# Splitting the final tile's second-layernorm inverse square root between the Vector and Pool engines

A Trainium2 kernel in raw Bass, reviewed for correctness before it was run.

## The reference

~~~python
import numpy as np
import jax
import jax.numpy as jnp
def _softmax(x, axis=-1):
    return jax.nn.softmax(x, axis=axis)
def _gelu(x):
    return jax.nn.gelu(x, approximate=True)
def _silu(x):
    return jax.nn.silu(x)
def _sigmoid(x):
    return jax.nn.sigmoid(x)
def _layernorm(x, axis=-1, eps=1e-05):
    m = jnp.mean(x, axis=axis, keepdims=True)
    v = jnp.var(x, axis=axis, keepdims=True)
    return (x - m) / jnp.sqrt(v + eps)
def _scatter_add(tgt, idx, src, axis=0):
    return tgt.at[idx].add(src)
def _segment_sum(src, seg, n):
    return jax.ops.segment_sum(src, seg, n)
kernel_name = 'mk_seq_postln_d1_jaxref_r4_e854fa'
def setup_inputs(seed: int=0):
    np.random.seed(seed)
    _w = jnp.asarray
    def _L0_attn_setup():
        import jax, jax.numpy as jnp
        import numpy as np
        B, S, D = (2, 512, 256)
        H = 16
        HD = D // H
        def _rope_tables(seq_len, head_dim, dtype):
            pos = jnp.arange(seq_len, dtype=dtype)
            inv = jnp.power(10000.0, -2.0 * jnp.arange(head_dim // 2, dtype=dtype) / head_dim)
            ang = pos[:, None] * inv[None, :]
            cos_pos = jnp.repeat(jnp.cos(ang), 2, axis=-1)
            sin_pos = jnp.repeat(jnp.sin(ang), 2, axis=-1)
            return (cos_pos, sin_pos)
        def _rotate_half_interleaved(x):
            x2 = jnp.stack([-x[..., 1::2], x[..., 0::2]], axis=-1)
            return x2.reshape(x.shape)
        key = jax.random.key(seed)
        ks = jax.random.split(key, 4)
        scale = 1.0 / np.sqrt(D)
        return {'hidden_states': jax.random.normal(ks[0], (B, S, D), jnp.float32), 'Wq': jax.random.normal(ks[1], (D, D), jnp.float32) * scale, 'bq': jnp.zeros((D,), jnp.float32), 'Wk': jax.random.normal(ks[2], (D, D), jnp.float32) * scale, 'bk': jnp.zeros((D,), jnp.float32), 'Wv': jax.random.normal(ks[3], (D, D), jnp.float32) * scale, 'bv': jnp.zeros((D,), jnp.float32)}
    _L0_attn_in = _L0_attn_setup()
    def _L0_ffn_setup():
        import jax, jax.numpy as jnp
        import numpy as np
        DIM = 256
        def _reference_tuple_inner(x, W_r, W_k, W_v, mu_r, mu_k):
            B, T, C = x.shape
            x_prev = jnp.concatenate([jnp.zeros((B, 1, C), x.dtype), x[:, :-1, :]], axis=1)
            xr = mu_r * x + (1.0 - mu_r) * x_prev
            xk = mu_k * x + (1.0 - mu_k) * x_prev
            r = jax.nn.sigmoid(jnp.einsum('btc,dc->btd', xr, W_r))
            k = jnp.einsum('btc,dc->btd', xk, W_k)
            k_act = jnp.square(jax.nn.relu(k))
            out = r * jnp.einsum('btc,dc->btd', k_act, W_v)
            new_state = x[:, -1, :]
            return (out, new_state)
        key = jax.random.key(seed)
        ks = jax.random.split(key, 6)
        B, T, C = (8, 512, DIM)
        x = jax.random.normal(ks[0], (B, T, C), dtype=jnp.float32)
        s = 1.0 / np.sqrt(C)
        W_r = jax.random.uniform(ks[1], (C, C), jnp.float32, -s, s)
        W_k = jax.random.uniform(ks[2], (C, C), jnp.float32, -s, s)
        W_v = jax.random.uniform(ks[3], (C, C), jnp.float32, -s, s)
        mu_r = jax.random.uniform(ks[4], (C,), jnp.float32)
        mu_k = jax.random.uniform(ks[5], (C,), jnp.float32)
        return {'x': x, 'W_r': W_r, 'W_k': W_k, 'W_v': W_v, 'mu_r': mu_r, 'mu_k': mu_k}
    _L0_ffn_in = _L0_ffn_setup()
    _d = {'L0_attn_hidden_states': _L0_attn_in['hidden_states'], 'L0_attn_Wq': _L0_attn_in['Wq'], 'L0_attn_bq': _L0_attn_in['bq'], 'L0_attn_Wk': _L0_attn_in['Wk'], 'L0_attn_bk': _L0_attn_in['bk'], 'L0_attn_Wv': _L0_attn_in['Wv'], 'L0_attn_bv': _L0_attn_in['bv'], 'L0_ffn_W_r': _L0_ffn_in['W_r'], 'L0_ffn_W_k': _L0_ffn_in['W_k'], 'L0_ffn_W_v': _L0_ffn_in['W_v'], 'L0_ffn_mu_r': _L0_ffn_in['mu_r'], 'L0_ffn_mu_k': _L0_ffn_in['mu_k']}
    _x0 = _d['L0_attn_hidden_states']
    _d['L0_attn_hidden_states'] = jax.random.normal(jax.random.fold_in(jax.random.key(seed), 1), (2, 2048, 256), dtype=_x0.dtype)
    del _x0
    return _d
def reference(L0_attn_hidden_states, L0_attn_Wq, L0_attn_bq, L0_attn_Wk, L0_attn_bk, L0_attn_Wv, L0_attn_bv, L0_ffn_W_r, L0_ffn_W_k, L0_ffn_W_v, L0_ffn_mu_r, L0_ffn_mu_k):
    def _L0_attn_ref(hidden_states, Wq, bq, Wk, bk, Wv, bv):
        import jax, jax.numpy as jnp
        import numpy as np
        B, S, D = (2, 512, 256)
        H = 16
        HD = D // H
        def _rope_tables(seq_len, head_dim, dtype):
            pos = jnp.arange(seq_len, dtype=dtype)
            inv = jnp.power(10000.0, -2.0 * jnp.arange(head_dim // 2, dtype=dtype) / head_dim)
            ang = pos[:, None] * inv[None, :]
            cos_pos = jnp.repeat(jnp.cos(ang), 2, axis=-1)
            sin_pos = jnp.repeat(jnp.sin(ang), 2, axis=-1)
            return (cos_pos, sin_pos)
        def _rotate_half_interleaved(x):
            x2 = jnp.stack([-x[..., 1::2], x[..., 0::2]], axis=-1)
            return x2.reshape(x.shape)
        b, s, d = hidden_states.shape
        q = hidden_states @ Wq + bq
        k = hidden_states @ Wk + bk
        v = hidden_states @ Wv + bv
        q = q.reshape(b, s, H, HD).transpose(0, 2, 1, 3)
        k = k.reshape(b, s, H, HD).transpose(0, 2, 1, 3)
        v = v.reshape(b, s, H, HD).transpose(0, 2, 1, 3)
        cos_pos, sin_pos = _rope_tables(s, HD, hidden_states.dtype)
        q = q * cos_pos + _rotate_half_interleaved(q) * sin_pos
        k = k * cos_pos + _rotate_half_interleaved(k) * sin_pos
        scores = jnp.einsum('bhqd,bhkd->bhqk', q, k) / jnp.sqrt(jnp.asarray(HD, hidden_states.dtype))
        probs = jax.nn.softmax(scores, axis=-1)
        ctx = jnp.einsum('bhqk,bhkd->bhqd', probs, v)
        ctx = ctx.transpose(0, 2, 1, 3).reshape(b, s, d)
        return ctx
    def _L0_ffn_ref(x, W_r, W_k, W_v, mu_r, mu_k):
        import jax, jax.numpy as jnp
        import numpy as np
        DIM = 256
        def _reference_tuple_inner(x, W_r, W_k, W_v, mu_r, mu_k):
            B, T, C = x.shape
            x_prev = jnp.concatenate([jnp.zeros((B, 1, C), x.dtype), x[:, :-1, :]], axis=1)
            xr = mu_r * x + (1.0 - mu_r) * x_prev
            xk = mu_k * x + (1.0 - mu_k) * x_prev
            r = jax.nn.sigmoid(jnp.einsum('btc,dc->btd', xr, W_r))
            k = jnp.einsum('btc,dc->btd', xk, W_k)
            k_act = jnp.square(jax.nn.relu(k))
            out = r * jnp.einsum('btc,dc->btd', k_act, W_v)
            new_state = x[:, -1, :]
            return (out, new_state)
        return _reference_tuple_inner(x, W_r, W_k, W_v, mu_r, mu_k)[0]
    x = L0_attn_hidden_states
    x = _layernorm(x + _L0_attn_ref(x, L0_attn_Wq, L0_attn_bq, L0_attn_Wk, L0_attn_bk, L0_attn_Wv, L0_attn_bv), axis=-1)
    x = _layernorm(x + _L0_ffn_ref(x, L0_ffn_W_r, L0_ffn_W_k, L0_ffn_W_v, L0_ffn_mu_r, L0_ffn_mu_k), axis=-1)
    return x
_drawn_inputs = setup_inputs
def setup_inputs(seed=0):
    import zlib
    import numpy as np
    out = dict(_drawn_inputs(seed))
    spreads = {'L0_attn_bq': (0.0, 0.8), 'L0_attn_bk': (0.0, 0.8), 'L0_attn_bv': (0.0, 0.1)}
    factors = {'L0_ffn_W_r': 3.17, 'L0_ffn_mu_r': 6.415}
    for name, (base, spread) in spreads.items():
        noise = np.random.default_rng([zlib.crc32(name.encode()), seed]).standard_normal(out[name].shape)
        drawn = base * np.exp(spread * noise) if base else spread * noise
        out[name] = jnp.asarray(drawn.astype(out[name].dtype))
    for name, factor in factors.items():
        out[name] = (out[name] * factor).astype(out[name].dtype)
    return out
~~~

## The kernel before

This version passed the check below.

Parts that the change does not touch are left out, as marked.

~~~python
import itertools
from contextlib import ExitStack
import numpy as np
import concourse.bass as bass
from concourse import mybir
F32 = mybir.dt.float32
BF16 = mybir.dt.bfloat16
ALU = mybir.AluOpType
ACT = mybir.ActivationFunctionType
AX = mybir.AxisListType
BATCH, SEQ, DIM = 2, 2048, 256
HEADS, HEAD_DIM = 16, 16
PAIRS = HEAD_DIM // 2
P = 128
CHUNKS = DIM // P
TOK = 512
HALF = SEQ // 2
BLOCKS = SEQ // TOK
TILES = SEQ // P
TPB = TOK // P
ALL_HEADS = BATCH * HEADS
LAST = ALL_HEADS - 1
A_GROUPS = BATCH * BLOCKS
PARTS = 3
BAND_GROUPS = [(a, PARTS - a) for a in range(PARTS)]
LOADS = 2 * PARTS
ROWS = sum(reps for _, reps in BAND_GROUPS) * HEAD_DIM
ROWS_M = ROWS + PARTS
VCOLS = 32
SCALE = float(HEAD_DIM) ** -0.5
EPS = 1e-5
DMA = 16
QUAD = 4
QUADS = ALL_HEADS // QUAD
QUAD_ROWS = QUAD * HEAD_DIM
QUAD_STEPS = 6
STACKS = 4
STAGES = 8
UNITS = TILES * BLOCKS
SCORE_BANKS = 3
PV_CREDIT = 2
RING_CREDIT = 2
MAX_UNITS = 2 * TILES
LEAD = 3
EARLY = 2 * LEAD
NEG_CYCLE = TILES - LEAD + 1
CTX_BUFS = 2
R_AHEAD = 2
FLIPS = 4 * 4
POOL_BLOCKS = 2
RECIP_CYCLE = 4
STAT_HEAD, STAT_CYCLE, AGGR_CYCLE = HEADS + 1, 7, 9
FLIP_HEAD, FLIP_CYCLES = HEADS + 8, (6, 10)
MIXED_BUFS = 3
GATE_BUFS = 3
POOL_OUT = BLOCKS
END = A_GROUPS - 1
LATE_TURNS = range(BLOCKS + 1, A_GROUPS)
POOL_LATE = range(BLOCKS + 2, A_GROUPS)
LATE = TPB - 2
def projections():
    for b in range(BATCH):
        first = b * QUADS // BATCH
        yield from (("qk", first, n) for n in range(BLOCKS))
        if b == 0:
            yield from (("v", b, n) for n in range(TILES // 2))
        yield from (("qk", g, n) for g in range(first + 1, first + QUADS // BATCH) for n in range(BLOCKS))
        if b > 0:
            yield from (("v", b, n) for n in range(TILES // 2))
WORK = list(projections())
EARLY_V = BLOCKS + TILES // 2
BEFORE_MAXIMA = EARLY_V + 1
FIRST_ORDER = [0, BLOCKS, 1, BLOCKS + 1, 2, 3]
PLACE = {n: place for place, n in enumerate([*FIRST_ORDER, *range(len(FIRST_ORDER), len(WORK))])}
STORED = {(g, n): s for s, (g, n) in enumerate((g, n) for kind, g, n in WORK if kind == "qk" and g > 0)}
# ... lines 76 to 98 left out
OPENING = [("max", 0, u) for u in range(MAX_UNITS)] + [("cut", 0, 0)]
OPENING += [("max", 1, 0), ("max", 1, 1), ("neg", 0, 0)] + [("max", 1, u) for u in range(2, EARLY)]
HELD_BACK = (("max", 0, MAX_UNITS - 1), ("max", 1, 1), ("max", 1, 2), ("max", 1, 3), ("max", 1, 4))
def ring_len(ops):
    return sum(kind in ("max", "neg") for kind, _, _ in ops)
RING_BASE = [ring_len(OPENING)]
FIRST_NEG_READ = ring_len(OPENING[:OPENING.index(("neg", 0, 0)) + 1])
for _h in range(ALL_HEADS):
    RING_BASE.append(RING_BASE[_h] + sum(ring_len(_ops) for _ops in period_ops(_h)))
RING_TOTAL = RING_BASE[ALL_HEADS]
# ... lines 109 to 116 left out
def build(nc, x_tok, x_ch, w_first, w_qk, b_qk, w_v, b_v, w_rkv, mu, cos_t, sin_t, ident, ident_h, out):
    raw_d = nc.dram_tensor("qk_raw", (QUADS, P, SEQ), F32, kind="Internal").ap()
    turned_d = nc.dram_tensor("y_turned_late", (A_GROUPS, CHUNKS * P, TOK), F32, kind="Internal").ap()
    with ExitStack() as ctx:
        def sb(name, shape, dt=F32):
            return ctx.enter_context(nc.sbuf_tensor(name, shape, dt))
        def pb(name, shape):
            return ctx.enter_context(nc.psum_tensor(name, shape, F32))
        def sem(name):
            return ctx.enter_context(nc.semaphore(name))
        v_all = sb("v_all", [P, ALL_HEADS, TILES, HEAD_DIM])
        xz = sb("xz", [P, BATCH * TILES * DIM])
        q_stack = sb("q_stack", [P, STACKS, SEQ], BF16)
        k_stack = sb("k_stack", [P, STACKS, SEQ], BF16)
# ... lines 131 to 135 left out
        id16 = sb("id16", [P, P], BF16)
        w_qk_s = sb("w_qk_s", [P, CHUNKS, QUADS // BATCH * P])
        w_v_s = sb("w_v_s", [P, CHUNKS, DIM])
        b_qk_s = sb("b_qk_s", [P, QUADS // BATCH + 1])
        b_v_s = sb("b_v_s", [P, DIM])
        w_rkv_s = sb("w_rkv_s", [P, 3, CHUNKS, DIM])
# ... lines 142 to 150 left out
        eps_s = sb("eps_s", [P, TILES])
        minus_half = sb("minus_half", [P, TILES])
        recip = sb("recip", [P, CTX_BUFS, TILES])
        stats = sb("stats", [P, BATCH * TILES, 6])
        moments = sb("moments", [P, BATCH * TILES, 2])
        rstd = sb("rstd", [P, BATCH * TILES])
        rstd2 = sb("rstd2", [P, BATCH * TILES])
        shift = sb("shift", [P, (A_GROUPS - POOL_OUT) * TPB])
        x_s = xz[:, :].rearrange("p (b c t) -> p b c t", b=BATCH, c=CHUNKS)
        z_all = xz[:, :].rearrange("p (t b d) -> p t b d", b=BATCH, d=DIM)
        stage = probs[:, :, :, :].rearrange("p g j t -> p (g j) t")
        cuts = rope[:, 0:3 * SEQ].bitcast(BF16).rearrange("p (b a t) -> p b a t", b=2, a=PARTS)
# ... lines 163 to 194 left out
        turn_ps = ring_ps[0]
        r_ps = [ring_ps[n != 1] for n in range(A_GROUPS)]
        final = item(LAST, TILES - 1, BLOCKS - 1)
        key_ps = [tuple(score_ps[(final - back) % SCORE_BANKS][:, :] for back in (2, 1)) for _ in range(A_GROUPS)]
        key_ps[END - 1] = tuple(ring_halves[0:2])
        last_value_ps = (score_ps[final % SCORE_BANKS], ring_halves[0], ring_halves[1], pv_ps)
        value_ps = (score_ps[final % SCORE_BANKS], pv_ps)
        x_in = [sem(f"x_in{i}") for i in range(A_GROUPS)]
        w_first_in = sem("w_first_in")
        b_first_in = sem("b_first_in")
# ... lines 205 to 243 left out
        stat_step = sem("stat_step")
        moments_ready = sem("moments_ready")
        eps_added = sem("eps_added")
        rstd_ready = sem("rstd_ready")
        rstd2_ready = sem("rstd2_ready")
        y_pool_ready = sem("y_pool_ready")
        flip_ready = sem("flip_ready")
# ... lines 251 to 282 left out
        def block_of(n):
            return slice(n * TOK, (n + 1) * TOK)
        def z_tile(tile):
            return z_all[:, tile % TILES, tile // TILES, :]
        def z_block(n):
            t = n % BLOCKS * TPB
            return z_all[:, t:t + TPB, n // BLOCKS, :]
        @block.sync
        def _(sp):
# ... lines 292 to 295 left out
            def load_part(h, part, t):
                buf, side, row = h % STACKS, h // QUAD % 2, h % QUAD * HEAD_DIM
                q = cuts[row:row + HEAD_DIM, side, :, t]
                k = cuts[QUAD_ROWS + row:QUAD_ROWS + row + HEAD_DIM, side, :, t]
                first = 0
                for a, reps in BAND_GROUPS:
                    rows = slice(first * HEAD_DIM, (first + reps) * HEAD_DIM)
                    first += reps
                    if a == part:
                        sp.dma_start(q_stack[rows, buf, t], q[:, a:a + 1, :].broadcast_to([HEAD_DIM, reps, t.stop - t.start]))\
# ... lines 306 to 356 left out
            for i in range(2):
                for part, signal in enumerate((high_ready, mid_ready, low_ready)):
                    sp.wait_ge(signal, 2 * (i + 1))
                    for _ in load_part(0, part, half_of(i)):
                        pass
            for n in range(BLOCKS, A_GROUPS):
                load_x(n)
            others = (x for h in range(1, QUAD) for x in load_stacks(h))
            for n, (kind, g, t) in enumerate(WORK):
                if kind == "qk" and g > 0:
                    store_raw(n)
                    for _ in range(2):
                        next(others, None)
                    if (g, t) == (1, BLOCKS - 1):
                        load_raw(1)
            load_neg(0)
            sp.wait_ge(evacuated, len(WORK) - BLOCKS)
            for b in range(BATCH):
                sp.dma_start(z_all[:, :, b, :], x_tok[b * SEQ:(b + 1) * SEQ, :].rearrange("(t p) d -> p t d", p=P))\
                    .then_inc(x_tok_in, DMA)
# ... lines 377 to 411 left out
            out_t = out.rearrange("(t p) d -> p t d", p=P)
            for g in range(A_GROUPS - 1):
                if g < POOL_OUT:
                    sp.wait_ge(out_ready, g + 1)
                else:
                    sp.wait_ge(act_out, (g - POOL_OUT + 1) * TPB)
                sp.dma_start(out_t[:, g * TPB:(g + 1) * TPB, :], z_block(g))\
                    .then_inc(out_done, DMA)
            for q in range(LATE, TPB):
                sp.wait_ge(last_ready, q - LATE + 1)
                sp.dma_start(out_t[:, END * TPB + q, :], z_block(END)[:, q]).then_inc(out_done, DMA)
            sp.wait_ge(out_done, DMA * (END + 1 + TPB - LATE))
        @block.tensor
        def _(pe):
            pe.sem_inc(pv_done, PV_CREDIT)
            def project(n):
# ... lines 428 to 433 left out
                if kind == "qk":
                    b, t = a * BATCH // QUADS, i * TOK
                    m = a % (QUADS // BATCH) * P
                    if n == 0:
                        pe.wait_ge(w_first_in, DMA)
# ... lines 439 to 461 left out
            def maximum(k, h, unit):
                pe.wait_ge(ring_freed, k + 1)
                buf, qt, lo = h % STACKS, unit // 2, unit % 2 * 2 * TOK
                if unit == 0:
                    pe.wait_ge(stack_in[buf], stacked(h))
                for c in range(2):
                    for g in range(0, P, VCOLS):
                        mm = pe.matmul(ring_ps[k % 2][g:g + VCOLS, c * TOK:(c + 1) * TOK],
                                       q_stack[0:ROWS, buf, qt * P + g:qt * P + g + VCOLS],
                                       k_stack[0:ROWS, buf, lo + c * TOK:lo + (c + 1) * TOK], start=True, stop=True)
                    if c:
                        mm.then_inc(ring_filled, 1)
# ... lines 474 to 523 left out
            def period(h):
                k = RING_BASE[h]
                pe.wait_ge(neg_in[h % STACKS], (h // STACKS + 1) * DMA)
                for kt, ops in enumerate(period_ops(h)):
                    work = ring_ops(ops, k)
                    k += ring_len(ops)
                    for j in range(BLOCKS):
# ... lines 531 to 543 left out
                        if j == 1:
                            for _ in range(2):
                                next(work, None)
                        if j == BLOCKS - 2:
                            pv_before(h, kt)
# ... lines 549 to 553 left out
                    if h == LAST and kt > 0:
                        next(first_r, None)
                if h == LAST:
                    for _ in first_r:
# ... lines 558 to 639 left out
        def _(act):
            act.dma_start(w_qk_s[:, :, 0:P], w_first).then_inc(w_first_in, DMA)
            act.wait_ge(b_first_in, DMA)
            def take(n):
# ... lines 644 to 649 left out
                else:
                    q = a % (QUADS // BATCH)
                    s = STORED[a, i]
                    after(act, stage_out[s % STAGES], s // STAGES * DMA)
# ... lines 654 to 738 left out
            def finish_tiles(n, count):
                act.wait_ge(shift_ready, n - POOL_OUT + 1)
                first, column = n * TPB, (n - POOL_OUT) * TPB
                for q in range(count):
                    act.activation(z_tile(first + q), z_tile(first + q), ACT.Identity,
                                   bias=shift[:, column + q:column + q + 1],
                                   scale=rstd2[:, first + q:first + q + 1]).then_inc(act_out, 1)
            act.wait_ge(c_small, 1)
            act.wait_ge(ones_set, 2)
            for n in range(R_AHEAD):
                sigmoid(n)
            take_key(0)
            for n in range(A_GROUPS - 1):
                if BLOCKS <= n + R_AHEAD + 1 < A_GROUPS:
                    take_turned(n + R_AHEAD + 1)
                if n + R_AHEAD < END:
# ... lines 755 to 760 left out
            finish_tiles(END - 1, TPB)
            finish_tiles(END, LATE)
            act.wait_ge(act_out, (END - POOL_OUT) * TPB + LATE)
            act.dma_start(out.rearrange("(t p) d -> p t d", p=P)[:, END * TPB:END * TPB + LATE, :], z_block(END)[:, 0:LATE])\
                .then_inc(out_done, DMA)
        @block.gpsimd
        def _(pool):
            pool.memset(k_stack[ROWS:ROWS_M, :, :], 1.0).then_inc(ones_set, 1)
            pool.wait_ge(ones_set, 1)
            pool.memset(zeros[:, :], 0.0)
            pool.memset(eps_s[:, :], EPS)
            pool.memset(minus_half[:, :], -0.5)
            pool.memset(v_aug[:, :, :, HEAD_DIM + 1:VCOLS], 0.0)
            pool.memset(v_aug[:, :, :, HEAD_DIM:HEAD_DIM + 1], 1.0).then_inc(ones_set, 1)
            pool.wait_ge(ones_set, 2)
            def lay_v(h):
# ... lines 777 to 779 left out
                pool.tensor_tensor(v_aug[:, h % 2, :, 0:HEAD_DIM], v_all[:, h],
                                   b_v_s[:, d:d + HEAD_DIM].unsqueeze(1).broadcast_to([P, TILES, HEAD_DIM]), ALU.add)\
                    .then_inc(v_aug_ready, 1)
            def cut_maxima(h):
                pool.wait_ge(neg_ready, h + 1)
                pool.tensor_tensor(neg_cuts[:, 0, :], neg_max[:, :], zeros[:, :], ALU.add).then_inc(neg_step, 1)
                pool.wait_ge(neg_step, h * 3 + 1)
                pool.tensor_tensor(neg_rest[:, :], neg_max[:, :], neg_cuts[:, 0, :], ALU.subtract).then_inc(neg_step, 1)
                pool.wait_ge(neg_step, h * 3 + 2)
                pool.tensor_tensor(neg_cuts[:, 1, :], neg_rest[:, :], zeros[:, :], ALU.add).then_inc(neg_step, 1)
                pool.wait_ge(neg_step, h * 3 + 3)
                pool.tensor_tensor(neg_cuts[:, 2, :], neg_rest[:, :], neg_cuts[:, 1, :], ALU.subtract)\
                    .then_inc(neg_cut, 1)
            def add_context(h):
# ... lines 794 to 799 left out
                z = z_heads[:, :, h, :]
                pool.tensor_tensor(z, z, ctx_part[:, :, :], ALU.add).then_inc(z_ready, 1)
            def turn_quad(g):
                pool.wait_ge(raw_in, 3 * g * DMA)
                pool.tensor_tensor(raw, raw, cos_s, ALU.mult).then_inc(quad_step, 1)
                pool.tensor_tensor(swapped, swapped, sin_s, ALU.mult).then_inc(quad_step, 1)
            def cut_quad_high(g):
                base = (g - 1) * QUAD_STEPS
                pool.wait_ge(quad_step, base + 2)
                pool.tensor_tensor(raw, raw, swapped, ALU.add).then_inc(quad_step, 1)
                if g > 1:
                    for b in range(STACKS):
                        pool.wait_ge(stack_in[b], stacked((g - 2) * QUAD + b))
                pool.wait_ge(quad_step, base + 3)
                pool.tensor_copy(cuts[:, g % 2, 0, :], raw).then_inc(quad_step, 1)
            def cut_quad_mid(g):
                base = (g - 1) * QUAD_STEPS
                pool.wait_ge(quad_step, base + 4)
                pool.tensor_tensor(raw, raw, cuts[:, g % 2, 0, :], ALU.subtract).then_inc(quad_step, 1)
                pool.wait_ge(quad_step, base + 5)
                pool.tensor_copy(cuts[:, g % 2, 1, :], raw).then_inc(quad_step, 1)
            def cut_quad_low(g):
                pool.wait_ge(quad_step, g * QUAD_STEPS)
                pool.tensor_tensor(cuts[:, g % 2, 2, :], raw, cuts[:, g % 2, 1, :], ALU.subtract).then_inc(quad_ready, 1)
            eps_count = [0]
            def inverse(dst, lo, hi, count, signal):
                pool.wait_ge(moments_ready, count)
                pool.tensor_tensor(dst[:, lo:hi], moments[:, lo:hi, 1], eps_s[:, 0:hi - lo], ALU.add).then_inc(eps_added, 1)
                eps_count[0] += 1
                pool.wait_ge(eps_added, eps_count[0])
                pool.tensor_tensor(dst[:, lo:hi], dst[:, lo:hi], minus_half[:, 0:hi - lo], ALU.pow).then_inc(signal, 1)
            def normalise(n, signal):
                pool.wait_ge(rstd_ready, n + 1)
                for q in range(TPB):
                    tile = n * TPB + q
                    ins = pool.tensor_scalar(y_blk[n][:, q, :], z_tile(tile), moments[:, tile, 0:1],
                                             rstd[:, tile:tile + 1], ALU.subtract, ALU.mult)
                ins.then_inc(signal, 1)
            pool.wait_ge(b_v_in, DMA)
            pool.wait_ge(evacuated, EARLY_V - BLOCKS)
            lay_v(0)
            lay_v(1)
            for tables in tables_in:
                pool.wait_ge(tables, 2 * DMA)
            turn_quad(1)
            cut_quad_high(1)
            cut_quad_mid(1)
            cut_quad_low(1)
            cut_maxima(0)
            pool.wait_ge(evacuated, len(WORK) - BLOCKS)
            pool.wait_ge(x_tok_in, BATCH * DMA)
            z_heads = z_all.rearrange("p t b (h d) -> p t (b h) d", d=HEAD_DIM)
            cut_maxima(1)
            for h in range(ALL_HEADS - 2):
                lay_v(h + 2)
                g = 2 + h // QUAD
                if g < QUADS:
                    if h % QUAD == 0:
                        turn_quad(g)
                    if h % QUAD == 1:
                        cut_quad_high(g)
                    if h % QUAD == 2:
                        cut_quad_mid(g)
                    if h % QUAD == 3:
                        cut_quad_low(g)
                add_context(h)
                for n in range(POOL_BLOCKS):
                    if h == STAT_HEAD + (n + 1) * TPB - 1:
                        inverse(rstd, n * TPB, (n + 1) * TPB, (n + 1) * TPB, rstd_ready)
                        normalise(n, y_pool_ready)
                if h + 2 < LAST:
                    cut_maxima(h + 2)
            add_context(LAST - 1)
            for n in range(POOL_BLOCKS, BLOCKS):
                inverse(rstd, n * TPB, (n + 1) * TPB, (n + 1) * TPB, rstd_ready)
            add_context(LAST)
            for n in range(BLOCKS, A_GROUPS):
                inverse(rstd, n * TPB, (n + 1) * TPB, (n + 1) * TPB, rstd_ready)
                if n in POOL_LATE:
                    normalise(n, y_pool_late)
            def invert_out(lo, hi):
                inverse(rstd2, lo, hi, BATCH * TILES + hi, rstd2_ready)
            for n in range(POOL_OUT):
                invert_out(n * TPB, (n + 1) * TPB)
                pool.wait_ge(rstd2_ready, n + 1)
                for tile in range(n * TPB, (n + 1) * TPB):
                    ins = pool.tensor_scalar(z_tile(tile), z_tile(tile), moments[:, tile, 0:1],
                                             rstd2[:, tile:tile + 1], ALU.subtract, ALU.mult)
                ins.then_inc(out_ready, 1)
            for n in range(POOL_OUT, END):
                invert_out(n * TPB, (n + 1) * TPB)
            for q in range(TPB - 1):
                pool.wait_ge(gated_ready, 2 * END + q + 1)
                pool.tensor_tensor(z_tile(END * TPB + q), gated[:, q], y_blk[END][:, q], ALU.add).then_inc(last_added, 1)
            for lo, hi in ((0, LATE), (LATE, 3), (3, 4)):
                invert_out(END * TPB + lo, END * TPB + hi)
        @block.vector
        def _(dve):
            def turn_block(n):
                t, bank = block_of(n), banks[n]
                dve.wait_ge(projected, PLACE[n] + 1)
                dve.stream_shuffle(swapped[:, t], bank, [lane ^ 1 for lane in range(32)]).then_inc(swap_ready, 1)
                if n == 0:
                    dve.wait_ge(b_first_in, DMA)
                dve.wait_ge(tables_in[n], 2 * DMA)
                dve.scalar_tensor_tensor(raw[:, t], bank, b_qk_s[:, 0:1], cos_s[:, t], ALU.add, ALU.mult)\
                    .then_inc(quad0_taken, 1)
                dve.wait_ge(swap_ready, n + 1)
                dve.scalar_tensor_tensor(swapped[:, t], swapped[:, t], b_qk_s[:, QUADS // BATCH:], sin_s[:, t],
                                         ALU.add, ALU.mult).then_inc(products, 1)
                dve.wait_ge(quad0_taken, n + 1)
                dve.wait_ge(products, n + 1)
                dve.tensor_tensor(raw[:, t], raw[:, t], swapped[:, t], ALU.add).then_inc(rot_ready, 1)
            def cut_rest(n):
                t = block_of(n)
                dve.wait_ge(high_ready, n + 1)
                dve.tensor_tensor(raw[:, t], raw[:, t], cuts[:, 0, 0, t], ALU.subtract).then_inc(rest_ready, 1)
            def cut_low(n):
                t = block_of(n)
                dve.wait_ge(mid_ready, n + 1)
                dve.tensor_tensor(cuts[:, 0, 2, t], raw[:, t], cuts[:, 0, 1, t], ALU.subtract).then_inc(low_ready, 1)
            dve.sem_inc(ring_freed, RING_CREDIT)
            turn_block(0)
            turn_block(1)
            cut_rest(0)
            turn_block(2)
            cut_rest(1)
            cut_low(0)
            cut_low(1)
            turn_block(3)
            cut_rest(2)
            cut_rest(3)
            cut_low(2)
            cut_low(3)
            def ring_reads(ops, k):
                for kind, h, unit in ops:
                    if kind == "cut":
                        dve.wait_ge(ring_freed, RING_CREDIT + k)
                        dve.tensor_reduce(neg_max[:, :], tile_max[:, h % 2], AX.X, ALU.max, negate=True)\
                            .then_inc(neg_ready, 1)
                        if h == LAST:
                            cut_last()
                    elif kind == "turn":
                        turn_context(h)
                    elif kind == "recip":
                        invert_sums(h)
                    elif kind == "stat":
                        dve.wait_ge(z_ready, HEADS)
                        dve.bn_stats(stats[:, h, :], z_tile(h)).then_inc(stat_step, 1)
                    elif kind == "aggr":
                        dve.wait_ge(stat_step, h + 1)
                        dve.bn_aggr(moments[:, h, :], stats[:, h, :]).then_inc(moments_ready, 1)
                    elif kind == "flip":
                        if h % TPB == 0:
                            dve.wait_ge(y_pool_ready, h // TPB + 1)
                            dve.wait_ge(quad_ready, QUADS - 1)
                        flip(h // TPB, h % TPB)
                    else:
                        slot = ring_ps[k % 2]
                        dve.wait_ge(ring_filled, k + 1)
                        k += 1
                        if kind == "max":
                            if unit == 0:
                                after(dve, neg_ready, h - 1)
                            dve.reduce_max(tile_max[:, h % 2, unit // 2, unit % 2:unit % 2 + 1], slot[:, :], AX.X)\
                                .then_inc(ring_freed, 1)
                        else:
                            dve.tensor_copy(neg_rows[0:PARTS * TILES, :], slot[0:PARTS * TILES, 0:P])\
                                .then_inc(ring_freed, 1)
            def cut_last():
                dve.wait_ge(neg_ready, LAST + 1)
                dve.wait_ge(neg_cut, LAST)
                dve.tensor_tensor(neg_cuts[:, 0, :], neg_max[:, :], zeros[:, :], ALU.add).then_inc(neg_step, 1)
                dve.wait_ge(neg_step, LAST * 3 + 1)
                dve.tensor_tensor(neg_rest[:, :], neg_max[:, :], neg_cuts[:, 0, :], ALU.subtract).then_inc(neg_step, 1)
                dve.wait_ge(neg_step, LAST * 3 + 2)
                dve.tensor_tensor(neg_cuts[:, 1, :], neg_rest[:, :], zeros[:, :], ALU.add).then_inc(neg_step, 1)
                dve.wait_ge(neg_step, LAST * 3 + 3)
                dve.tensor_tensor(neg_cuts[:, 2, :], neg_rest[:, :], neg_cuts[:, 1, :], ALU.subtract)\
                    .then_inc(neg_cut, 1)
            def turn_context(h):
                dve.wait_ge(pv_done, PV_CREDIT + (h + 1) * TILES)
                after(dve, ctx_ready, h - CTX_BUFS + 1)
                dve.transpose(ctx_turn[:, h % CTX_BUFS].rearrange("p c v -> p (c v)"), pv_ps[:, :]).then_inc(pv_turned, 1)
            def invert_sums(h):
                dve.wait_ge(pv_turned, h + 1)
                dve.reciprocal(recip[:, h % CTX_BUFS], ctx_turn[:, h % CTX_BUFS, :, HEAD_DIM]).then_inc(recip_ready, 1)
            stat_count = [POOL_BLOCKS * TPB]
            def tile_stats(tiles):
                base = stat_count[0]
                stat_count[0] += len(tiles)
                for n, tile in enumerate([*tiles, None]):
                    if tile is not None:
                        dve.bn_stats(stats[:, tile, :], z_tile(tile)).then_inc(stat_step, 1)
                    if n:
                        dve.wait_ge(stat_step, base + n)
                        dve.bn_aggr(moments[:, tiles[n - 1], :], stats[:, tiles[n - 1], :]).then_inc(moments_ready, 1)
            def normalise(n):
                dve.wait_ge(rstd_ready, n + 1)
                for q in range(TPB):
                    tile = n * TPB + q
                    ins = dve.tensor_scalar(y_blk[n][:, q, :], z_tile(tile), moments[:, tile, 0:1],
                                            rstd[:, tile:tile + 1], ALU.subtract, ALU.mult)
                ins.then_inc(y_ready if n >= BLOCKS else y_late_ready, 1)
            def flip(n, q):
# ... lines 1005 to 1022 left out
            def before_tokens(n):
                dve.wait_ge(y_landed[n], FLIPS * DMA)
                after(dve, mixed_ready, n)
                for w in range(2):
                    for c in range(CHUNKS):
                        ins = dve.tensor_scalar(prev_part[:, w, c, 1:], y_ch[:, n % 2, c, 0:TOK - 1], mu_c[:, w, c:c + 1],
                                                None, ALU.mult)
                ins.then_inc(prev_ready, 1)
            def edge(n):
# ... lines 1032 to 1037 left out
            def mix(n):
# ... lines 1039 to 1041 left out
                for w in range(2):
                    for c in range(CHUNKS):
                        ins = dve.scalar_tensor_tensor(mixed[:, n % MIXED_BUFS, w, c, :], y_ch[:, n % 2, c, :],
                                                       mu_s[:, w, c:c + 1], prev_part[:, w, c, :],
                                                       ALU.mult, ALU.add)
                ins.then_inc(mixed_ready, 1)
                if n + 1 < A_GROUPS:
                    edge(n + 1)
            def finish(n, half):
# ... lines 1051 to 1055 left out
                dve.wait_ge(gated_ready, 2 * n + half + 1)
                dve.tensor_tensor(z_block(n)[:, t], gated[:, t], y_blk[n][:, t], ALU.add).then_inc(z2_ready, 1)
            def block_stats(n, half):
                dve.wait_ge(z2_ready, 2 * n + half + 1)
                tile_stats(range(n * TPB + 2 * half, n * TPB + 2 * half + 2))
            def shift_out(lo, hi, inverted):
                dve.wait_ge(rstd2_ready, inverted)
                column = lo - POOL_OUT * TPB
                dve.scalar_tensor_tensor(shift[:, column:column + hi - lo], moments[:, lo:hi, 0], -1.0, rstd2[:, lo:hi],
                                         ALU.mult, ALU.mult).then_inc(shift_ready, 1)
            def normalise_out(lo, hi, inverted):
                dve.wait_ge(rstd2_ready, inverted)
                for tile in range(lo, hi):
                    ins = dve.tensor_scalar(z_tile(tile), z_tile(tile), moments[:, tile, 0:1],
                                            rstd2[:, tile:tile + 1], ALU.subtract, ALU.mult)
                ins.then_inc(last_ready, 1)
            def period(h):
                k = RING_BASE[h]
                for ops in period_ops(h):
                    ring_reads(ops, k)
                    k += ring_len(ops)
            ring_reads(OPENING, 0)
            for h in range(LAST):
                period(h)
            dve.wait_ge(c_in, 2 * DMA)
            dve.tensor_scalar(mu_c[:, :, :], mu_s[:, :, :], -1.0, 1.0, ALU.mult, ALU.add).then_inc(c_small, 1)
            period(LAST)
            dve.wait_ge(c_small, 1)
            edge(0)
            before_tokens(0)
            mix(0)
            turn_context(LAST - 1)
            invert_sums(LAST - 1)
            before_tokens(1)
            mix(1)
            tile_stats(range(POOL_BLOCKS * TPB, TILES))
            for n in range(POOL_BLOCKS, BLOCKS):
                normalise(n)
                flip_block(n)
            before_tokens(2)
            mix(2)
            before_tokens(3)
            turn_context(LAST)
            invert_sums(LAST)
            def halves(step, n):
                for half in range(2):
                    step(n, half)
            def stats_of(n):
                tile_stats(range(n * TPB, (n + 1) * TPB))
            mix(BLOCKS - 1)
            dve.wait_ge(z_ready, ALL_HEADS)
            stats_of(BLOCKS)
            stats_of(BLOCKS + 1)
            normalise(BLOCKS)
            normalise(BLOCKS + 1)
            flip_late(BLOCKS + 1)
            halves(finish, 0)
            stats_of(BLOCKS + 2)
            mix(BLOCKS)
            halves(finish, 1)
            stats_of(BLOCKS + 3)
            flip_late(BLOCKS + 2)
            halves(block_stats, 0)
            mix(BLOCKS + 1)
            halves(finish, 2)
            flip_late(BLOCKS + 3)
            halves(block_stats, 1)
            mix(BLOCKS + 2)
            halves(finish, 3)
            halves(block_stats, 2)
            mix(BLOCKS + 3)
            halves(block_stats, 3)
            for n in range(POOL_OUT, END):
                halves(finish, n)
                halves(block_stats, n)
                shift_out(n * TPB, (n + 1) * TPB, n + 1)
            def gate_tile(q):
                dve.wait_ge(kv_ready, 2 * END + q + 1)
                dve.wait_ge(gate_ready, END + 1 + q // 2)
                dve.tensor_tensor(gated[:, q], last_value_ps[q][:, 0:DIM],
                                  gate[:, END % GATE_BUFS, q], ALU.mult).then_inc(gated_ready, 1)
            first = END * TPB
            gate_tile(0)
            gate_tile(1)
            dve.wait_ge(last_added, 1)
            tile_stats([first])
            gate_tile(2)
            dve.wait_ge(last_added, 2)
            tile_stats([first + 1])
            gate_tile(3)
            dve.wait_ge(gated_ready, 2 * END + TPB)
            dve.tensor_tensor(z_tile(first + 3), gated[:, 3], y_blk[END][:, 3], ALU.add).then_inc(z2_ready, 1)
            dve.wait_ge(last_added, 3)
            tile_stats([first + 2])
            shift_out(first, first + LATE, END + 1)
            dve.wait_ge(z2_ready, 2 * END + 1)
            tile_stats([first + 3])
            normalise_out(first + 2, first + 3, END + 2)
            normalise_out(first + 3, first + 4, END + 3)
def rotary_tables():
    inv = np.power(np.float32(10000.0), np.float32(-2.0) * np.arange(PAIRS, dtype=np.float32) / np.float32(HEAD_DIM))
    ang = np.arange(SEQ, dtype=np.float32)[None, :] * inv.astype(np.float32)[:, None]
    cos, sin = np.cos(ang).astype(np.float32), np.sin(ang).astype(np.float32)
    return (np.tile(np.repeat(cos, 2, axis=0), (P // HEAD_DIM, 1)),
            np.tile(np.stack([-sin, sin], axis=1).reshape(HEAD_DIM, SEQ), (P // HEAD_DIM, 1)))
def kernel(**inputs):
    import concourse.bacc as bacc
    from concourse.bass_utils import run_bass_kernel_spmd
    import ml_dtypes
    x = np.asarray(inputs["L0_attn_hidden_states"]).reshape(BATCH * SEQ, DIM)
    wq, wk, wv = (np.asarray(inputs[f"L0_attn_W{n}"]) for n in "qkv")
    bq, bk, bv = (np.asarray(inputs[f"L0_attn_b{n}"]) for n in "qkv")
    quads = [np.arange(q * QUAD_ROWS, (q + 1) * QUAD_ROWS) for q in range(DIM // QUAD_ROWS)]
    cos_t, sin_t = rotary_tables()
    arrays = {
        "x_tok": x,
        "x_ch": np.ascontiguousarray(x.T).reshape(CHUNKS, P, BATCH * SEQ),
        "w_first": np.concatenate([wq[:, quads[0]], wk[:, quads[0]]], axis=1).reshape(CHUNKS, P, P).transpose(1, 0, 2),
        "w_qk": np.concatenate([w[:, q] for q in quads[1:] for w in (wq, wk)], axis=1),
        "b_qk": np.stack([np.concatenate([bq[q], bk[q]]) for q in [*quads, quads[0] ^ 1]], axis=1),
        "w_v": wv,
        "b_v": bv,
        "w_rkv": np.stack([np.asarray(inputs[f"L0_ffn_W_{n}"]).T for n in "rkv"]),
        "mu": np.stack([np.asarray(inputs[f"L0_ffn_mu_{n}"]).reshape(CHUNKS, P) for n in "rk"]).transpose(2, 0, 1),
        "cos_t": cos_t,
        "sin_t": sin_t,
        "ident": np.eye(P, dtype=np.float32),
        "ident_h": np.eye(P, dtype=ml_dtypes.bfloat16),
    }
    arrays = {n: np.ascontiguousarray(a) for n, a in arrays.items()}
    nc = bacc.Bacc("TRN2", target_bir_lowering=False, num_devices=1)
    args = [nc.dram_tensor(n, a.shape, mybir.dt.from_np(a.dtype), kind="ExternalInput").ap()
            for n, a in arrays.items()]
    out = nc.dram_tensor("out", (BATCH * SEQ, DIM), F32, kind="ExternalOutput").ap()
    build(nc, *args, out)
    r = run_bass_kernel_spmd(nc, [arrays], core_ids=[0])
    return r.results[0]["out"].reshape(BATCH, SEQ, DIM)
~~~

## The change

At the tail of the kernel, the last token tile's variance travels from Vector to Pool for an epsilon add and a power, then back to Vector for the output normalisation. The change has Vector, which has just produced the variance, add epsilon itself and write the sum into `rstd2`. Pool then only raises it to the power −0.5. One Pool instruction and its self-wait leave the critical end of the kernel, and the arithmetic is unchanged.

~~~diff
--- before.py
+++ after.py
@@ -890,10 +890,13 @@
                 invert_out(n * TPB, (n + 1) * TPB)
             for q in range(TPB - 1):
                 pool.wait_ge(gated_ready, 2 * END + q + 1)
                 pool.tensor_tensor(z_tile(END * TPB + q), gated[:, q], y_blk[END][:, q], ALU.add).then_inc(last_added, 1)
-            for lo, hi in ((0, LATE), (LATE, 3), (3, 4)):
+            for lo, hi in ((0, LATE), (LATE, 3)):
                 invert_out(END * TPB + lo, END * TPB + hi)
+            tile = A_GROUPS * TPB - 1
+            pool.wait_ge(eps_added, eps_count[0] + 1)
+            pool.tensor_tensor(rstd2[:, tile:], rstd2[:, tile:], minus_half[:, 0:1], ALU.pow).then_inc(rstd2_ready, 1)
         @block.vector
         def _(dve):
             def turn_block(n):
                 t, bank = block_of(n), banks[n]
@@ -1149,8 +1152,10 @@
             tile_stats([first + 2])
             shift_out(first, first + LATE, END + 1)
             dve.wait_ge(z2_ready, 2 * END + 1)
             tile_stats([first + 3])
+            dve.wait_ge(moments_ready, 2 * BATCH * TILES)
+            dve.tensor_scalar(rstd2[:, first + 3:], moments[:, first + 3:, 1], EPS, None, ALU.add).then_inc(eps_added, 1)
             normalise_out(first + 2, first + 3, END + 2)
             normalise_out(first + 3, first + 4, END + 3)
 def rotary_tables():
     inv = np.power(np.float32(10000.0), np.float32(-2.0) * np.arange(PAIRS, dtype=np.float32) / np.float32(HEAD_DIM))
~~~

## The check

The check is the build for the chip, then a run in the instruction-level simulator with its race detector on. The run must end, and the outputs must be finite and agree with the reference within bounds. The ways it can end:

A. it passes
B. a data race: two accesses to the same memory (SBUF, PSUM or DRAM) that nothing orders, a PSUM bank conflict among them
C. a semaphore race: a wait that different increments can meet, or an increment or clear that is not ordered with a wait and can change what the wait sees
D. deadlock or hang: instructions wait on each other for ever, whether the build finds the cycle, the simulator stops, or the run times out
E. NaN or inf turns up in an output or on the way
F. wrong values: finite, but they differ from the reference by more than the check allows
G. a read of memory that was never written or still holds another tile's data, or an access out of bounds
H. the build refuses the kernel: no space, an operand or instruction that the hardware rules do not allow, or a check of the builder such as low-precision accumulation
I. the chip stops the program with an error

## The review, before the run

**Constants.** `END` is 7, `TPB` 4, `LATE` 2 and `POOL_OUT` 4, with 32 tiles per layernorm. The last block starts at tile 28, so `first + 3` and `A_GROUPS * TPB - 1` both name tile 31.

**Shapes and values, safe.** `rstd2[:, tile:]`, `rstd2[:, first + 3:]` and `moments[:, first + 3:, 1]` are each one column in range. `minus_half[:, 0:1]` was set in Pool's prologue. Vector's `tensor_scalar(..., EPS, None, ALU.add)` computes the same fp32 sum that Pool took from `eps_s`.

**Data on column 31, safe.** `bn_aggr` writes the moments, and `dve.wait_ge(moments_ready, 2 * BATCH * TILES)` waits for 64. That is all 32 + 32 aggregations, so Vector's read-after-write on itself is covered. Pool's power waits for all increments of `eps_added`, so it follows Vector's write. `normalise_out(first + 3, first + 4, END + 3)` waits for `rstd2_ready` 10, which is the power. Pool may be working on column 30 while Vector writes column 31, but the bytes are disjoint.

**`rstd2_ready` counts, safe.** There are four increments for `POOL_OUT`, three up to `END`, then 8 for tiles 28–29, 9 for tile 30 and 10 for tile 31. The waits for `END + 1`, `END + 2` and `END + 3` still match.

**Deadlock, none.** Vector's add needs `rstd2_ready` 8 (through `shift_out`) and its own statistics. Pool reaches 8 with `moments_ready` 62 and 9 with 63. Both come before Vector's new instruction.

**`eps_added`, the least trusted place.** Until now Pool alone incremented it, so each self-wait in `inverse` could be met only by Pool's preceding add. Now Vector increments it too.
- Eight calls for `rstd`, seven for the first seven output blocks and one for tiles 28–29 bring the count to 16.
- For tile 30, Pool issues its add with the 17th increment, then `pool.wait_ge(eps_added, eps_count[0])` waits for 17.
- The new Pool wait, `eps_count[0] + 1`, is 18. It needs every increment, so that wait is sound by itself.

The question is whether Vector's increment is ordered after Pool's wait for 17. Walking Vector backwards from the new `tensor_scalar`:
- `moments_ready` 64 is Vector's own signal.
- `tile_stats([first + 3])` waits only for Vector's `stat_step`.
- `z2_ready` is Vector's own as well.
- `shift_out(first, first + LATE, END + 1)` waits for `rstd2_ready` 8, which proves only that Pool finished tiles 28–29, with `eps_added` at 16.

Nothing makes Vector wait for tile 30's epsilon add or for `rstd2_ready` 9. The wait for 9 sits in `normalise_out(first + 2, first + 3, END + 2)`, one line after the increment.

So with the count at 16, Pool's add for tile 30 and Vector's add for tile 31 are concurrent. If Vector's increment lands first it makes 17 and meets Pool's wait. Pool could then take the power of column 30 while its own add is still in flight. The Trainium skill's GPSIMD page says that consecutive Pool instructions are not a barrier between the Q7 cores, so the semaphore is what must vouch for that add.

In likely timing Pool's small add finishes well before Vector completes `shift_out`, `bn_stats`, `bn_aggr` and the new add. The numbers would then be right, but timing is not an ordering, and the race detector looks for orderings.

The kernel's own style agrees. `cut_last` takes over Pool's `neg_step` on Vector only after `dve.wait_ge(neg_cut, LAST)`. Some other results split over engines have separate semaphores, such as `z2_ready` and `last_added`. The new code has neither safeguard. A private semaphore, or placing the add after the wait for `rstd2_ready` 9, would close it.

A data race on `rstd2` column 30 is the other way a detector could express the same hole. A pass requires a detector that follows only the order that happened.

Chances: A 13%, B 6%, C 77%, D 1%, E 0.5%, F 1%, G 0.5%, H 0.5%, I 0.5%.

Forecast: C

## The result

The version failed with a semaphore race.

~~~text
SemaphoreRace: DVE (I-33854) increments semaphore 167:eps_added from 17 to 18 and is not ordered after Pool (I-31018)'s wait for it >= 17, which can be met by Pool (I-31016) (incremented it to 17) and also by this update: on hardware the wait may pass after either.
~~~

## The repair

A later version passed the same check. Against the failing version:

~~~diff
--- before.py
+++ after.py
@@ -238,18 +238,19 @@
         recip_ready = sem("recip_ready")
         ctx_ready = sem("ctx_ready")
         x_tok_in = sem("x_tok_in")
         z_ready = sem("z_ready")
         c_in = sem("c_in")
         c_small = sem("c_small")
         stat_step = sem("stat_step")
         moments_ready = sem("moments_ready")
         eps_added = sem("eps_added")
+        last_eps = sem("last_eps")
         rstd_ready = sem("rstd_ready")
         rstd2_ready = sem("rstd2_ready")
         y_pool_ready = sem("y_pool_ready")
         flip_ready = sem("flip_ready")
         y_landed = [sem(f"y_landed{n}") for n in range(BLOCKS)]
         y_late_ready = sem("y_late_ready")
         y_pool_late = sem("y_pool_late")
         late_flipped = sem("late_flipped")
         late_out = [sem(f"late_out{n}") for n in LATE_TURNS]
@@ -888,19 +889,19 @@
                 ins.then_inc(out_ready, 1)
             for n in range(POOL_OUT, END):
                 invert_out(n * TPB, (n + 1) * TPB)
             for q in range(TPB - 1):
                 pool.wait_ge(gated_ready, 2 * END + q + 1)
                 pool.tensor_tensor(z_tile(END * TPB + q), gated[:, q], y_blk[END][:, q], ALU.add).then_inc(last_added, 1)
             for lo, hi in ((0, LATE), (LATE, 3)):
                 invert_out(END * TPB + lo, END * TPB + hi)
             tile = A_GROUPS * TPB - 1
-            pool.wait_ge(eps_added, eps_count[0] + 1)
+            pool.wait_ge(last_eps, 1)
             pool.tensor_tensor(rstd2[:, tile:], rstd2[:, tile:], minus_half[:, 0:1], ALU.pow).then_inc(rstd2_ready, 1)
         @block.vector
         def _(dve):
             def turn_block(n):
                 t, bank = block_of(n), banks[n]
                 dve.wait_ge(projected, PLACE[n] + 1)
                 dve.stream_shuffle(swapped[:, t], bank, [lane ^ 1 for lane in range(32)]).then_inc(swap_ready, 1)
                 if n == 0:
                     dve.wait_ge(b_first_in, DMA)
@@ -1148,19 +1149,19 @@
             gate_tile(3)
             dve.wait_ge(gated_ready, 2 * END + TPB)
             dve.tensor_tensor(z_tile(first + 3), gated[:, 3], y_blk[END][:, 3], ALU.add).then_inc(z2_ready, 1)
             dve.wait_ge(last_added, 3)
             tile_stats([first + 2])
             shift_out(first, first + LATE, END + 1)
             dve.wait_ge(z2_ready, 2 * END + 1)
             tile_stats([first + 3])
             dve.wait_ge(moments_ready, 2 * BATCH * TILES)
-            dve.tensor_scalar(rstd2[:, first + 3:], moments[:, first + 3:, 1], EPS, None, ALU.add).then_inc(eps_added, 1)
+            dve.tensor_scalar(rstd2[:, first + 3:], moments[:, first + 3:, 1], EPS, None, ALU.add).then_inc(last_eps, 1)
             normalise_out(first + 2, first + 3, END + 2)
             normalise_out(first + 3, first + 4, END + 3)
 def rotary_tables():
     inv = np.power(np.float32(10000.0), np.float32(-2.0) * np.arange(PAIRS, dtype=np.float32) / np.float32(HEAD_DIM))
     ang = np.arange(SEQ, dtype=np.float32)[None, :] * inv.astype(np.float32)[:, None]
     cos, sin = np.cos(ang).astype(np.float32), np.sin(ang).astype(np.float32)
     return (np.tile(np.repeat(cos, 2, axis=0), (P // HEAD_DIM, 1)),
             np.tile(np.stack([-sin, sin], axis=1).reshape(HEAD_DIM, SEQ), (P // HEAD_DIM, 1)))
 def kernel(**inputs):
~~~

## Which parts matter

Each of these was run through the same check:

- only the part of the repair at lines 247 to 247 (from `rstd_ready = sem("rstd_ready")`) of the failing version: failed with a semaphore race, as before
- the repair without its part at lines 897 to 897 (from `pool.wait_ge(eps_added, eps_count[0] + 1)`) of the failing version: deadlocked ("DeadlockException: Deadlock detected! / simulate(): machine quiescent with 7 timeline(s) still parked — deadlock: /   core 0 I-31020: parked on SemWait { wait: SyncWait { sync_type: semaphore, id: 167, ant_name: Some("eps_added"), wait_mode: sem_ge_imm, wait_value: Some(18), wait_reg: None }, receive_overhead_ns: 35 }")
- the repair without its part at lines 1157 to 1157 (from `dve.tensor_scalar(rstd2[:, first + 3:], moments[:, first + 3:, 1], EPS`) of the failing version: failed with a semaphore race, as before

## Why

The fault is a shared semaphore. Pool alone used to increment `eps_added`, once per call of `inverse`, and then waited for its own running count: `pool.wait_ge(eps_added, eps_count[0])`. The change gives that semaphore a second producer, Vector's `.then_inc(eps_added, 1)` on the add for tile 31.

The numbers match the message.
- The `rstd` calls are 2 in the head loop, 2 for blocks 2–3 and 4 for blocks 4–7, which makes 8.
- `invert_out` adds 4 for the first output blocks, 3 up to `END` and 1 for tiles 28–29, which brings the count to 16.
- The call for tile 30 issues the 17th increment, and Pool then waits for 17. That is the wait the tool names.
- Vector's add is the update "from 17 to 18".

In the simulated run Pool's increment came first, so Pool's wait may have been met as planned. The tool objects because no ordering forces that.

Before its add, Vector waits for `shift_out(first, first + LATE, END + 1)`, that is `rstd2_ready` 8. This proves only that Pool finished tiles 28–29, with `eps_added` at 16. The other waits between there and the add, on `stat_step`, `z2_ready` and `moments_ready`, are for Vector's own increments. The wait for `rstd2_ready` 9, which would prove that Pool had passed its wait for 17, is in `normalise_out(first + 2, first + 3, END + 2)`, after the increment. So Vector could raise the count from 16 to 17 while Pool's add for tile 30 was still unfinished, and Pool's wait would pass on the wrong event.

Pool's new wait for 18 is not the racy one. It needs all 18 increments, whatever order they come in.

The repair gives Vector's add its own semaphore. Three lines do it, and they belong together.
- `last_eps = sem("last_eps")` only declares it. Run alone, the race remained.
- `.then_inc(last_eps, 1)` on Vector's add removes the race, because `eps_added` again has one producer. With this line left out, the race remained.
- `pool.wait_ge(last_eps, 1)` keeps Pool's power behind Vector's add. With it left out, the run deadlocked: `eps_added` has 17 increments in all, and the instruction parked on 18 never got the last one.

No line of the repair is unrelated. The repair without its declaration was not run, but the other two lines use the name.

This cures the fault. The wait for 17 can now be met only by Pool's own 17th increment, and `last_eps` has one increment and one wait. The arithmetic and the placement of the add are unchanged.

Placing Vector's add after the normalisation of tile 30 would also order the increment behind `rstd2_ready` 9. That variant was not run.

The evidence does not show whether any value would have been wrong, since the run stopped on the race.

## On a chip

The early pass of Pool's wait is possible on a chip by the code's ordering, but whether it would spoil the power of tile 30's column is shown by nothing here. The add and the power touch the same partitions, and the Trainium skill's GPSIMD Engine Reference reports stale reads only where a different Q7 core wrote them, while saying nothing of a core reading back its own unfinished write. Vector also has several instructions to finish while Pool runs one small add, so the bad order is unlikely in time.

## The review in hindsight

The review was right in letter and place. The deciding step was to walk Vector backwards from the new `tensor_scalar` and ask of each wait what it proves about Pool. `shift_out` proved only `rstd2_ready` 8, and the wait for 9 stood "one line after the increment". The review also counted 16, 17 and 18 explicitly and cleared the wait for 18. That put the fault on the older wait inside `inverse`, a line the change did not edit.

One argument rested on a case that the page does not describe. The review said that "the semaphore is what must vouch for that add", on the ground that consecutive Pool instructions are not a barrier between the Q7 cores. The page's hazard is a read of partitions that another core wrote, and here both instructions cover the same partitions. The verdict did not need that argument, because a wait that two unordered increments can meet is already the finding.

The two cures it named were a private semaphore, which is the repair that passed, and moving the add behind `rstd2_ready` 9, which was not run.

## What to carry to other kernels

When work moves from one engine to another and keeps its semaphore, check the older waits on that semaphore as well as the new one. A self-wait on a running count that was sound with one engine incrementing can become unsound when a second engine increments too, so check that each new increment is ordered against every such wait it could help to meet. A wait for the full total can be sound while an earlier wait for total minus one is not. When a private semaphore is the cure, move the increment and the wait together: moving only the increment deadlocked here, and moving only the wait left the race.
